# A change to a kernel

A Trainium2 kernel in raw Bass. Each change is traced through the code before it is run; then its result is given, and at the end why.

## The inputs

From the reference program:

~~~python
kernel_name = 'mk_xattn_seq_d1_seqx_r4_dbc7b7'
~~~

The reference program's inputs, by name, type and shape:

~~~text
x: float32 [16, 128, 320]
ctx_2048: float32 [16, 128, 512]
L0_xattn_to_q_w: float32 [320, 320]
L0_xattn_to_k_w: float32 [512, 320]
L0_xattn_to_v_w: float32 [512, 320]
L0_xattn_to_k_object_w: float32 [512, 320]
L0_xattn_to_v_object_w: float32 [512, 320]
L0_xattn_to_k_others_w: float32 [512, 320]
L0_xattn_to_v_others_w: float32 [512, 320]
L0_xattn_to_k_ip_w: float32 [512, 320]
L0_xattn_to_v_ip_w: float32 [512, 320]
L0_xattn_to_out_w: float32 [320, 320]
L0_xattn_to_out_b: float32 [320]
~~~

## The kernel

This version passes the check below. Parts that the changes do not touch are left out, as marked.

~~~python
from contextlib import ExitStack
import numpy as np
import concourse.bass as bass
from concourse import mybir
F32 = mybir.dt.float32
F32R = mybir.dt.float32r
BF16 = mybir.dt.bfloat16
ALU = mybir.AluOpType
ACT = mybir.ActivationFunctionType
AX_X = mybir.AxisListType.X
B, S, C, CA = 16, 128, 320, 512
H, HD = 20, 16
G = 4
N_TXT, N_OBJ, N_OTH = 77, 4, 4
N_IP = S - N_TXT - N_OBJ - N_OTH
N_BIG = N_TXT + N_IP
N_SML = N_OBJ
PAIRS = B // 2
T2 = 2 * S
SCALE = 1.0 / float(np.sqrt(HD))
KC = CA // 128
XC = [128, 128, C - 256]
HT = 4
NT = H // HT
SLOTS_Q = [0, 0, 0, 1, 1, 2]
SLOTS_K = [0, 1, 2, 0, 1, 0]
KS = 16 * len(SLOTS_Q)
HH = H // 2
MS = 3 * G
MR = MS * HH
TERMS_C = [(128, k, i, j) for k in range(2) for i, j in ((0, 0), (0, 1), (1, 0))] + [(128, 2, 0, 0), (XC[2], 2, 1, 0)]
OW = (G + 1) * HD
CHUNKS_01, CHUNK_2 = 0, 1
Q_ORDER, K_ORDER = (CHUNKS_01, CHUNK_2), (CHUNK_2, CHUNKS_01)
RELAY = 12 * 16
N_VDMA = 4 * 16
class Pair:
    def __init__(self, index, parity, use):
        self.i, self.par, self.use = index, parity, use
def pair(i):
    return Pair(i, i % 2, i // 2)
def build(nc, xT, xn, cM, cS, wq, wkt, wvt, wki, wvi, wko, wvo, wkh, wvh, wo, bo, ident_d, krow_d, ind_d, out):
    ctx = ExitStack()
    with ctx:
        def sb(name, shape, dt=F32):
            return ctx.enter_context(nc.sbuf_tensor(name, shape, dt))
        def ps(name, shape):
            return ctx.enter_context(nc.psum_tensor(name, shape, F32))
        def sem(name):
            return ctx.enter_context(nc.semaphore(name))
        wq_then_on = sb("wq_then_on", [128, 3 * C])
        wo_then_res = sb("wo_then_res", [128, 3 * C])
        wq_sb = wq_then_on[:, :].rearrange("p (k n) -> p k n", k=3)
        wo_sb = wo_then_res[:, :].rearrange("p (k n) -> p k n", k=3)
        wk_sb = [sb(f"wk_sb{g}", [128, KC, C]) for g in range(2)]
        wv_sb = [sb(f"wv_sb{g}", [128, KC, C]) for g in range(2)]
# ... lines 57 to 62 left out
        bias = sb("bias", [128, C])
# ... lines 64 to 67 left out
        wq_h = [sb(f"wq_h{k}", [128, 3, C], F32R) for k in range(2)]
        wo_h = [sb(f"wo_h{k}", [128, 3, C], F32R) for k in range(2)]
        wv_h = [[sb(f"wv_h{g}{k}", [128, KC, C], F32R) for k in range(2)] for g in range(2)]
        xT_sb = sb("xT_sb", [128, 2, 3, T2])
        cT_sb = sb("cT_sb", [128, 2, KC, 2 * N_BIG])
# ... lines 73 to 90 left out
        vs_dram = nc.dram_tensor("vs_dram", (PAIRS, 2, 2 * N_SML, C), F32, kind="Internal").ap()
# ... lines 92 to 94 left out
        mT = sb("mT", [MR, 2, 128], BF16)
        pT = wks_then_pT[:, :].rearrange("p (t j s) -> p t j s", t=NT, j=HT)
        rz = sb("rz", [128, 2, HT, G])
        og = wvs_then_og[:, :].rearrange("p (b h g d) -> p b h g d", b=2, h=H, g=G)
        os = vsm_then_os[:, :].rearrange("p (h y d) -> p h y d", h=H, y=2)
        on = wq_then_on[:, 0:2 * 3 * 128].rearrange("p (b n) -> p b n", b=2)
        oT = [sb(f"oT{k}", [128, 2, 3 - k, 128], F32R) for k in range(2)]
        res = wo_then_res[:, 0:2 * C].rearrange("p (b n) -> p b n", b=2)
        ps_s = [ps(f"ps_s{k}", [128, HT, S]) for k in range(2)]
        ps_t = [ps(f"ps_t{k}", [128, HT, S]) for k in range(2)]
        ps_o = [ps(f"ps_o{k}", [128, 512]) for k in range(2)]
        ps_p = [ps(f"ps_p{k}", [128, 512]) for k in range(2)]
        w_ks, w_vs, w_q, w_k, w_v, w_o = (sem(n) for n in ("w_ks", "w_vs", "w_q", "w_k", "w_v", "w_o"))
        consts, zeros, spread_in, krow_in = sem("consts"), sem("zeros"), sem("spread_in"), sem("krow_in")
        w_hi, w_lo, x_hi, x_lo, c_hi, c_lo = (sem(n) for n in ("w_hi", "w_lo", "x_hi", "x_lo", "c_hi", "c_lo"))
        x_in = [sem(f"x_in{p}") for p in range(2)]
        c_in = [sem(f"c_in{p}") for p in range(2)]
        xn_in = [sem(f"xn_in{b}") for b in range(2)]
        casts = sem("casts")
        q_done, k_done, v_done = sem("q_done"), sem("k_done"), sem("v_done")
        q_hi, k_hi, q_rest, k_rest = sem("q_hi"), sem("k_hi"), sem("q_rest"), sem("k_rest")
        q_mid, k_mid, k_small = sem("q_mid"), sem("k_mid"), sem("k_small")
        q_parts, k_parts = sem("q_parts"), sem("k_parts")
        q_st = [sem(f"q_st{p}") for p in range(2)]
        k_st = [sem(f"k_st{p}") for p in range(2)]
        v_put, vip_out = sem("v_put"), sem("vip_out")
        v_in = [sem(f"v_in{p}") for p in range(2)]
        s_done, s_max, m_chain, m_parts = sem("s_done"), sem("s_max"), sem("m_chain"), sem("m_parts")
        mt_done, mt_out, m_st = sem("mt_done"), sem("mt_out"), sem("m_st")
        t_done, t_exp, pv_done = sem("t_done"), sem("t_exp"), sem("pv_done")
        z_inv, o_norm, o_half, o_sum = sem("z_inv"), sem("o_norm"), sem("o_half"), sem("o_sum")
        ot_low, x_low2, o_tail = sem("ot_low"), sem("x_low2"), sem("o_tail")
        ot_done, ot_out, out_done, xb_done, res_done = (
            sem(n) for n in ("ot_done", "ot_out", "out_done", "xb_done", "res_done"))
        stored = [sem(f"stored{b}") for b in range(2)]
        sm_k, sm_v, sm_hi, sm_rest, sm_mid, sm_parts, sm_vout, sm_dram = (
            sem(n) for n in ("sm_k", "sm_v", "sm_hi", "sm_rest", "sm_mid", "sm_parts", "sm_vout", "sm_dram"))
        block = ctx.enter_context(nc.Block())
        @block.sync
        def _(sp):
            xn_v = xn.rearrange("(p b q) n -> p b q n", b=2, q=S)
            out_v = out.rearrange("(p b q) n -> p b q n", b=2, q=S)
            def addresses(i, *tensors):
                if not isinstance(i, int):
                    for t in tensors:
                        sp.snap(i * (t.size() // t.shape[0]) * 4)
            def load_x_turned(i, p):
                sp.dma_start(xT_sb[:, p, :, :], xT[i].rearrange("(k p) t -> p k t", p=128)).then_inc(x_in[p], 16)
            def load_tokens(i, p):
                load_x_turned(i, p)
                sp.dma_start(cT_sb[:, p, :, :], cM[i].rearrange("(k p) t -> p k t", p=128)).then_inc(c_in[p], 16)
            def load_next(q):
                addresses(q.i, xT, cM)
                sp.wait_ge(v_done, 3 * (q.i - 1))
                load_tokens(q.i, q.par)
            def stack(q, parts, slots, to, part_done, done, order):
                for n, c in enumerate(order):
# ... lines 152 to 160 left out
            def stack_q(q):
                stack(q, qp, SLOTS_Q, qst, (q_hi, q_mid, q_parts), q_st, Q_ORDER)
            def stack_k(q):
                sp.wait_ge(k_small, 2 * q.i + 1)
                stack(q, kp_v, SLOTS_K, kst, (k_hi, k_mid, k_parts), k_st, K_ORDER)
            def spread_v(q):
                for g in range(2):
                    k0 = N_BIG + g * N_SML
                    sp.dma_start(vbd[k0:k0 + N_SML, q.par, :, 2 + g, :],
                                 vs_dram[q.i, :, g * N_SML:(g + 1) * N_SML, :].rearrange("b t n -> t b n"))\
                      .then_inc(v_in[q.par], 16)
                sp.wait_ge(vip_out, q.i + 1)
                for b in range(2):
                    sp.dma_start(vbd[N_TXT:N_BIG, q.par, b, 1, :], vip[b * N_IP:(b + 1) * N_IP, :])\
                      .then_inc(v_in[q.par], 16)
            def load_x(a, b):
                sp.dma_start(xn_sb[:, b, :], xn_v[a, b]).then_inc(xn_in[b], 16)
            def store(a, b):
                sp.wait_ge(res_done, 2 * a + b + 1)
                sp.dma_start(out_v[a, b], res[:, b, :]).then_inc(stored[b], 16)
            def step(q, a, first=False):
                if a is not None:
                    if not first:
                        sp.wait_ge(xb_done, 2 * a - 1)
                    load_x(a, 0)
                if q is not None:
                    stack_k(q)
                    stack_q(q)
                if a is not None:
                    if not first:
                        store(a - 1, 1)
                        sp.wait_ge(xb_done, 2 * a)
                    load_x(a, 1)
                if q is not None:
                    if not (isinstance(q.i, int) and q.i < 2):
                        sp.wait_ge(pv_done, 2 * NT * (q.i - 1))
                    spread_v(q)
                if a is not None:
                    store(a, 0)
            load_x_turned(0, 0)
            sp.dma_start(wq_sb[:, :, :], wq.rearrange("(k p) n -> p k n", p=128)).then_inc(w_q, 16)
            sp.dma_start(cS_sb[:, :, :], cS.rearrange("(k p) t -> p k t", p=128)).then_inc(w_ks, 16)
            for g, wk in enumerate((wko, wkh)):
                sp.dma_start(wks_sb[:, g, :, :], wk.rearrange("(k p) n -> p k n", p=128)).then_inc(w_ks, 16)
            sp.dma_start(cT_sb[:, 0, :, :], cM[0].rearrange("(k p) t -> p k t", p=128)).then_inc(c_in[0], 16)
            for g, wk in enumerate((wkt, wki)):
                sp.dma_start(wk_sb[g][:, :, :], wk.rearrange("(k p) n -> p k n", p=128)).then_inc(w_k, 16)
            for g, wv in enumerate((wvo, wvh)):
                sp.dma_start(wvs_sb[:, g, :, :], wv.rearrange("(k p) n -> p k n", p=128)).then_inc(w_vs, 16)
            for g, wv in enumerate((wvt, wvi)):
                sp.dma_start(wv_sb[g][:, :, :], wv.rearrange("(k p) n -> p k n", p=128)).then_inc(w_v, 16)
            load_tokens(1, 1)
            sp.dma_start(wo_sb[:, :, :], wo.rearrange("(k p) n -> p k n", p=128)).then_inc(w_o, 16)
            stack_q(pair(0))
            sp.dma_start(ident[:, :], ident_d).then_inc(consts, 16)
            sp.dma_start(krow_f[:, :], krow_d).then_inc(consts, 16)
            sp.dma_start(bias[:, :], bo.partition_broadcast(128)).then_inc(consts, 16)
            stack_k(pair(0))
            for p in range(2):
                for b in range(2):
                    sp.dma_start(vbd[:, p, b, G, :], ind_d).then_inc(spread_in, 16)
            sp.wait_ge(casts, 4)
            for p in range(2):
                sp.dma_start(kst[p][KS:KS + MS, :, :], krow[:, :].rearrange("r (o t) -> r o t", o=1)
                             .to_broadcast([MS, H, T2])).then_inc(krow_in, 16)
            sp.wait_ge(sm_vout, 2)
            for g in range(2):
                sp.dma_start(vs_dram.rearrange("p b r n -> (p b) r n")[:, g * N_SML:(g + 1) * N_SML, :],
                             vsm[:, g, :]).then_inc(sm_dram, 16)
            sp.wait_ge(sm_dram, 32)
            sp.wait_ge(zeros, 1)
            spread_v(pair(0))
            load_next(pair(2))
            sp.wait_ge(w_lo, 4)
            step(pair(1), 0, first=True)
            load_next(pair(3))
            step(pair(2), 1)
            with sp.Fori(0, (PAIRS - 4) // 2) as j:
                load_next(Pair(4 + 2 * j, 0, 2 + j))
                step(Pair(3 + 2 * j, 1, 1 + j), 2 + 2 * j)
                load_next(Pair(5 + 2 * j, 1, 2 + j))
                step(Pair(4 + 2 * j, 0, 2 + j), 3 + 2 * j)
            step(pair(PAIRS - 1), PAIRS - 2)
            step(None, PAIRS - 1)
            store(PAIRS - 1, 1)
            for b in range(2):
                sp.wait_ge(stored[b], 16 * PAIRS)
        @block.tensor
        def _(pe):
            def q_chunk(q, to, c):
                cols = slice(c * 128, c * 128 + XC[c])
                if isinstance(q.i, int) and q.i == 0:
                    terms = [(wq_sb[0:XC[k], k, cols], xT_sb[0:XC[k], q.par, k, :]) for k in range(3)]
                else:
                    terms = [(wq_h[i][0:rows, k, cols], xT_h[j][0:rows, k, :]) for rows, k, i, j in TERMS_C]
                for n, (w, x) in enumerate(terms):
                    mm = nc.tensor.matmul(to, w, x, start=(n == 0), stop=(n == len(terms) - 1))
                return mm
            def project_q01(q):
                if isinstance(q.i, int) and q.i == 0:
                    pe.wait_ge(w_q, 16)
                    pe.wait_ge(x_in[0], 16)
                else:
                    pe.wait_ge(k_rest, 2 * q.i + 1)
                    pe.wait_ge(x_lo, q.i)
                    pe.wait_ge(x_low2, q.i)
                for c in range(2):
                    mm = q_chunk(q, ps_p[0][:, c * T2:(c + 1) * T2], c)
                mm.then_inc(q_done, 1)
            def project_q2(q):
                if not (isinstance(q.i, int) and q.i == 0):
                    pe.wait_ge(k_rest, 2 * q.i + 2)
                q_chunk(q, ps_p[1][0:XC[2], 0:T2], 2).then_inc(q_done, 1)
            def k_chunk(q, bank, at, c):
                w = XC[c]
                view = ps_p[bank][0:w, at:at + T2].rearrange("p (b t) -> p b t", b=2)
                for g, (t0, n) in enumerate(((0, N_TXT), (N_TXT, N_IP))):
                    rhs = cT_sb[:, q.par, :, 2 * t0:2 * (t0 + n)].rearrange("p k (b t) -> p k b t", b=2)
                    for k in range(KC):
                        mm = nc.tensor.matmul(view[:, :, t0:t0 + n], wk_sb[g][:, k, c * 128:c * 128 + w],
                                              rhs[:, k, :, :], start=(k == 0), stop=(k == KC - 1))
                return mm
            def project_k2(q):
                pe.wait_ge(c_in[q.par], 16 * (q.use + 1))
                if isinstance(q.i, int) and q.i == 0:
                    pe.wait_ge(q_rest, 1)
                else:
                    pe.wait_ge(vip_out, q.i)
                k_chunk(q, 0, 0, 2).then_inc(k_done, 1)
            def project_k01(q, c):
                if c == 0:
                    if isinstance(q.i, int) and q.i == 0:
                        pe.wait_ge(q_rest, 2)
                    else:
                        pe.wait_ge(v_put, 2 * q.i)
                    k_chunk(q, 1, 0, 0)
                else:
                    k_chunk(q, 1, T2, 1).then_inc(k_done, 1)
            def project_v(q, n, part=(0, 1)):
                if 0 in part:
                    if n < 2 and isinstance(q.i, int) and q.i == 0:
                        pe.wait_ge(k_rest, 1 + n)
                    elif n < 2:
                        pe.wait_ge(q_rest, 2 * q.i + 1 + n)
                    else:
                        pe.wait_ge(v_put, 2 * q.i + 1)
                    if n == 0 and not (isinstance(q.i, int) and q.i == 0):
                        pe.wait_ge(c_lo, q.i)
                t0, m = [(0, N_TXT), (N_TXT, N_TXT), (2 * N_TXT, 2 * N_IP)][n]
                if isinstance(q.i, int) and q.i == 0:
                    terms = [(cT_sb[:, 0, k, t0:t0 + m], wv_sb[n // 2][:, k, :]) for k in range(KC)]
                else:
                    terms = [(cT_h[i][:, k, t0:t0 + m], wv_h[n // 2][j][:, k, :])
                             for k in range(KC) for i, j in ((0, 0), (0, 1), (1, 0))]
                half = len(terms) // 2
                for i in range(half * part[0], half * (part[-1] + 1)):
                    mm = nc.tensor.matmul(ps_p[n % 2][0:m, 0:C], *terms[i], start=(i == 0), stop=(i == len(terms) - 1))
                if 1 in part:
                    mm.then_inc(v_done, 1)
# ... lines 320 to 333 left out
            def turn_maxima(a, b):
                n = 2 * a.i + b
                pe.wait_ge(m_parts, n + 1)
                for half in range(2):
                    mm = nc.tensor.matmul(ps_s[1][0:MR, half, :], mp[:, half, :, :, :].rearrange("p a g h -> p (a g h)"),
                                          identb[:, :], start=True, stop=True)
                mm.then_inc(mt_done, 1)
            def exp_tile(a, b, t, fresh, last=False):
                n = 2 * a.i + b
                bank = t_bank(b, 1 + t)
                if last and t < 2:
                    pe.wait_ge(t_exp, NT * n + t - 1)
                    if b == 0 and t == 0:
                        pe.wait_ge(res_done, n - 1)
                elif t >= 2:
                    pe.wait_ge(t_exp, NT * n + t - 1)
                elif not fresh:
                    if t == 1:
                        pe.wait_ge(ot_low, n)
                    elif not (first_pair(a) and b == 1):
                        pe.wait_ge(res_done, n - 1)
                if t == 0:
                    pe.wait_ge(m_st, 16 * (n + 1))
                for j in range(HT):
                    h = t * HT + j
                    mm = nc.tensor.matmul(ps_t[bank][:, j, :], kst[a.par][:, h, b * S:(b + 1) * S],
                                          qst[a.par][:, h, b * S:(b + 1) * S], start=True, stop=True)
                mm.then_inc(t_done, 1)
# ... lines 362 to 375 left out
            def turn_heads(n, b, last=False):
                if last:
                    bank = ps_p[0][:, :]
                    if b == 1:
                        pe.wait_ge(ot_low, n - 1)
                    else:
                        pe.wait_ge(vip_out, PAIRS)
                else:
                    bank = ps_t[t_bank(b, 0)][:, :, :].rearrange("p j t -> p (j t)")
                    pe.wait_ge(t_exp, NT * n)
                pe.wait_ge(o_sum, n)
                for c in range(3):
                    cols = slice(c * 128, (c + 1) * 128)
                    mm = nc.tensor.transpose(bank[:, cols], on[:, 1 - b, cols], ident[:, :])
                mm.then_inc(ot_done, 1)
            def turn_heads_tail(c):
                if c == 0:
                    pe.wait_ge(ot_low, B - 1)
                pe.wait_ge(o_tail, (2, 4, 6)[c])
                cols = slice(c * 128, (c + 1) * 128)
                to = ps_p[0][:, cols] if c < 2 else ps_s[0][:, 0, :]
                mm = nc.tensor.transpose(to, on[:, 1, cols], ident[:, :])
                if c > 0:
                    mm.then_inc(ot_done, 1)
            def output(n, b, last=False):
# ... lines 401 to 408 left out
                for m, (rows, k, i, j) in enumerate(TERMS_C):
                    if last and n == B and k == 2 and TERMS_C[m - 1][1] == 1:
                        pe.wait_ge(ot_low, B + 1)
                    mm = nc.tensor.matmul(bank[:, 0:C], oT[j][0:rows, 1 - b, k, :], wo_h[i][0:rows, k, :],
                                          start=(m == 0), stop=(m == len(TERMS_C) - 1))
                mm.then_inc(out_done, 1)
            def attend(a, b, fresh, nxt, nb):
                n = 2 * a.i + b
                if nxt is not None:
                    if nb == 0:
                        pe.wait_ge(q_st[nxt.par], RELAY * (nxt.use + 1))
                        pe.wait_ge(k_st[nxt.par], RELAY * (nxt.use + 1))
                    score_tile(nxt, nb, 0, False)
                    score_tile(nxt, nb, 1, False)
                for t in range(NT):
                    value_tile(a, b, t, fresh)
                    if t + 2 < NT:
                        exp_tile(a, b, t + 2, fresh)
                        if nxt is not None:
                            score_tile(nxt, nb, t + 2, False)
                if not fresh:
                    output(n, b)
                if nxt is not None:
                    turn_maxima(nxt, nb)
            def step(q, a, first=False, last=False):
                if first:
                    for t in range(2, 4):
                        score_tile(a, 0, t, True)
                    project_k2(q)
                    score_tile(a, 0, 4, True)
                    project_k01(q, 0)
                    pe.wait_ge(casts, 4)
                    turn_maxima(a, 0)
                    project_k01(q, 1)
                elif q is not None:
                    project_k2(q)
                    for c in range(2):
                        project_k01(q, c)
                if first:
                    pe.wait_ge(w_lo, 4)
                    project_q01(q)
                    project_q2(q)
                    pe.wait_ge(krow_in, 32)
                    for t in range(2):
                        exp_tile(a, 0, t, True)
                    pe.wait_ge(spread_in, 64)
                    pe.wait_ge(consts, 48)
                else:
                    turn_heads(2 * a.i, 0)
                    exp_tile(a, 0, 0, False)
                    if q is not None:
                        project_q01(q)
                    exp_tile(a, 0, 1, False)
                    if q is not None:
                        project_q2(q)
                attend(a, 0, first, a, 1)
                if q is not None:
                    project_v(q, 0)
                    if not last:
                        project_v(q, 1)
                turn_heads(2 * a.i + 1, 1)
                if q is not None:
                    project_v(q, 2)
                for t in range(2):
                    exp_tile(a, 1, t, False)
                attend(a, 1, False, q, 0)
            pe.wait_ge(casts, 2)
            for _ in range(9):
                nc.tensor.matmul(ps_t[0][:, :, :], qp[:, 0, 0, 0:128], qp[:, 0, 0:2, :], start=True, stop=True)
            project_q01(pair(0))
            project_q2(pair(0))
            pe.wait_ge(w_ks, 48)
            small_k = ps_s[0][:, :, :].rearrange("p j t -> p (j t)")
            for g in range(2):
                for c in range(3):
# ... lines 484 to 545 left out
        def _(act):
            def q_high(q, c):
                act.wait_ge(q_done, 2 * q.i + 1 + c)
                if c == 0:
                    if not (isinstance(q.i, int) and q.i == 0):
                        act.wait_ge(q_st[1 - q.par], RELAY * (q.use + q.par))
                    nc.scalar.activation(qp[:, 0, 0:2, :].rearrange("p c t -> p (c t)"), ps_p[0][:, :],
                                         ACT.Copy).then_inc(q_hi, 1)
                else:
                    nc.scalar.activation(qp[0:XC[2], 0, 2, :], ps_p[1][0:XC[2], 0:T2], ACT.Copy).then_inc(q_hi, 1)
            def k_small_out(q):
                if not (isinstance(q.i, int) and q.i == 0):
                    act.wait_ge(k_st[1 - q.par], RELAY * (q.use + q.par))
                small = ksm[:, :, :, :, :].rearrange("p a c (i b) r -> p i (a c) b r", b=2)
                nc.scalar.activation(kp[:, :, :, :, N_BIG:S].rearrange("p a c b r -> p (a c) b r"),
                                     small[:, q.i, :, :, :], ACT.Copy).then_inc(k_small, 2)
            def k_high(q, n):
                act.wait_ge(k_done, 2 * q.i + 1 + n)
                if K_ORDER[n] == CHUNKS_01:
                    src = ps_p[1][:, :].rearrange("p (m t) -> p m t", t=S)
                    dst = kp[:, 0, 0:2, :, :].rearrange("p c b t -> p (c b) t")
                    nc.scalar.activation(dst[:, :, 0:N_BIG], src[:, :, 0:N_BIG], ACT.Copy).then_inc(k_hi, 1)
                else:
                    src = ps_p[0][0:XC[2], 0:T2].rearrange("p (m t) -> p m t", t=S)
                    nc.scalar.activation(kp[0:XC[2], 0, 2, :, 0:N_BIG], src[:, :, 0:N_BIG], ACT.Copy).then_inc(k_hi, 1)
            def q_middle(q, c):
                act.wait_ge(q_rest, 2 * q.i + 1 + c)
                rows, cs = (128, slice(0, 2)) if c == 0 else (XC[2], slice(2, 3))
                nc.scalar.activation(qp[0:rows, 1, cs, :], qr[0:rows, cs, :], ACT.Copy).then_inc(q_mid, 1)
            def k_middle(q, n):
                act.wait_ge(k_rest, 2 * q.i + 1 + n)
                rows, cs = (128, slice(0, 2)) if K_ORDER[n] == CHUNKS_01 else (XC[2], slice(2, 3))
                nc.scalar.activation(kp[0:rows, 1, cs, :, 0:N_BIG].rearrange("p c b t -> p (c b) t"),
                                     kr[0:rows, cs, :, :].rearrange("p c b t -> p (c b) t"), ACT.Copy).then_inc(k_mid, 1)
            def v_text(q, b, last=False):
                act.wait_ge(v_done, 3 * q.i + (3 if last else 1 + b))
                nc.scalar.activation(vbd[0:N_TXT, q.par, b, 0, :], ps_p[b][0:N_TXT, 0:C], ACT.Copy).then_inc(v_put, 1)
            def v_image(q, last=False):
                act.wait_ge(v_done, 3 * q.i + (2 if last else 3))
                if not (isinstance(q.i, int) and q.i == 0):
                    act.wait_ge(v_in[1 - q.par], N_VDMA * (q.use + q.par))
                nc.scalar.activation(vip[:, :], ps_p[0][0:2 * N_IP, 0:C], ACT.Copy).then_inc(vip_out, 1)
            def heads_out(n, b, last=False):
                act.wait_ge(ot_done, n)
                flat = ps_p[0][:, :] if last else ps_t[t_bank(b, 0)][:, :, :].rearrange("p j t -> p (j t)")
                dst = oT[0][:, 1 - b, :, :].rearrange("p c t -> p (c t)")
                nc.scalar.activation(dst, flat[:, 0:384], ACT.Copy).then_inc(ot_out, 1)
            def maxima_out(a, b):
                n = 2 * a.i + b
                act.wait_ge(mt_done, n + 1)
                if not (first_pair(a) and b == 0):
                    act.wait_ge(m_st, 16 * n)
                nc.scalar.activation(mT[:, :, :], ps_s[1][0:MR, 0:2, :], ACT.Copy).then_inc(mt_out, 1)
                act.wait_ge(mt_out, n + 1)
                act.dma_start(qst[a.par][KS:KS + MS, :, b * S:(b + 1) * S],
                              mT[:, :, :].rearrange("p f q -> p (f q)")).then_inc(m_st, 16)
            def exponentials(a, b, t, fresh):
                n = 2 * a.i + b
                bank = t_bank(b, 1 + t)
                act.wait_ge(t_done, NT * n + t + 1)
                if not fresh:
                    act.wait_ge(pv_done, NT * (n - 1) + t + 1)
                nc.scalar.activation(pT[:, t, :, :], ps_t[bank][:, :, :], ACT.Exp, scale=SCALE)\
                  .then_inc(t_exp, 1)
            def high_halves(q):
                act.wait_ge(x_in[q.par], 16 * (q.use + 1))
                act.wait_ge(q_done, 2 * q.i)
                nc.scalar.activation(xT_h[0][:, :, :], xT_sb[:, q.par, :, :], ACT.Copy).then_inc(x_hi, 1)
            def high_context(q):
                act.wait_ge(c_in[q.par], 16 * (q.use + 1))
                act.wait_ge(v_done, 3 * q.i)
                nc.scalar.activation(cT_h[0][:, :, :], cT_sb[:, q.par, :, :], ACT.Copy).then_inc(c_hi, 1)
            def attend(a, b, fresh, nxt, nb, middle=None):
                for t in range(2, NT):
                    exponentials(a, b, t, fresh)
                    if t == 3 and middle is not None:
                        q_middle(middle, 1)
                if nxt is not None:
                    maxima_out(nxt, nb)
            def step(q, a, first=False, last=False):
                if q is not None:
                    if not first:
                        high_halves(q)
                        high_context(q)
                    k_small_out(q)
                    k_high(q, 0)
                    k_middle(q, 0)
                    if first:
                        maxima_out(a, 0)
                    k_high(q, 1)
                if not first:
                    heads_out(2 * a.i, 0)
                if q is not None:
                    k_middle(q, 1)
                if not first:
                    exponentials(a, 0, 0, False)
                if q is not None:
                    q_high(q, 0)
                if not first:
                    exponentials(a, 0, 1, False)
                if q is not None:
                    q_middle(q, 0)
                    q_high(q, 1)
                if first:
                    for t in range(2):
                        exponentials(a, 0, t, True)
                attend(a, 0, first, a, 1, q)
                if q is not None:
                    v_text(q, 0)
                    if not last:
                        v_text(q, 1)
                heads_out(2 * a.i + 1, 1)
                exponentials(a, 1, 0, False)
                if q is not None:
                    v_image(q, last)
                exponentials(a, 1, 1, False)
                attend(a, 1, False, q, 0)
            q_high(pair(0), 0)
            q_middle(pair(0), 0)
            q_high(pair(0), 1)
            q_middle(pair(0), 1)
            nc.scalar.activation(wq_h[0][:, :, :], wq_sb[:, :, :], ACT.Copy).then_inc(w_hi, 1)
            act.wait_ge(sm_k, 1)
            small_k = ps_s[0][:, :, :].rearrange("p j t -> p (j t)")
            nc.scalar.activation(ksm[:, 0, :, :, :].rearrange("p c b r -> p (c b r)"), small_k[:, 0:384],
                                 ACT.Copy).then_inc(sm_hi, 1)
            act.wait_ge(sm_parts, 1)
            k_small_out(pair(0))
            k_high(pair(0), 0)
            k_middle(pair(0), 0)
            k_high(pair(0), 1)
            k_middle(pair(0), 1)
            act.wait_ge(w_v, 32)
            for g in range(2):
                nc.scalar.activation(wv_h[g][0][:, :, :], wv_sb[g][:, :, :], ACT.Copy).then_inc(w_hi, 1)
            act.wait_ge(w_o, 16)
            nc.scalar.activation(wo_h[0][:, :, :], wo_sb[:, :, :], ACT.Copy).then_inc(w_hi, 1)
            for g in range(2):
                act.wait_ge(sm_v, g + 1)
                nc.scalar.activation(vsm[:, g, :], ps_o[g][0:B * N_SML, 0:C], ACT.Copy).then_inc(sm_vout, 1)
            act.wait_ge(zeros, 1)
            v_text(pair(0), 0)
            v_text(pair(0), 1)
            v_image(pair(0))
            high_halves(pair(1))
            high_context(pair(1))
            step(pair(1), pair(0), first=True)
            step(pair(2), pair(1))
            with act.Fori(0, (PAIRS - 4) // 2) as j:
                step(Pair(3 + 2 * j, 1, 1 + j), Pair(2 + 2 * j, 0, 1 + j))
                step(Pair(4 + 2 * j, 0, 2 + j), Pair(3 + 2 * j, 1, 1 + j))
            step(pair(PAIRS - 1), pair(PAIRS - 2), last=True)
            a = pair(PAIRS - 1)
            v_text(a, 1, last=True)
            heads_out(B - 2, 0, last=True)
            for b in range(2):
                for t in range(NT):
# ... lines 703 to 706 left out
                    exponentials(a, b, t, False)
            act.wait_ge(ot_done, B)
            nc.scalar.activation(oT[0][:, 1, 0:2, :].rearrange("p c t -> p (c t)"), ps_p[0][:, 0:256],
                                 ACT.Copy).then_inc(ot_out, 1)
            act.wait_ge(ot_done, B + 1)
            nc.scalar.activation(oT[0][:, 1, 2, :], ps_s[0][:, 0, :], ACT.Copy).then_inc(ot_out, 1)
        @block.vector
        def _(dve):
            def q_low(q, c):
                dve.wait_ge(q_hi, 2 * q.i + 1 + c)
                if not (isinstance(q.i, int) and q.i == 0):
                    dve.wait_ge(q_parts, 2 * q.i)
                if c == 0:
                    nc.vector.tensor_tensor(qr[:, 0:2, :].rearrange("p c t -> p (c t)"), ps_p[0][:, :],
                                            qp[:, 0, 0:2, :].rearrange("p c t -> p (c t)"), ALU.subtract).then_inc(q_rest, 1)
                else:
                    nc.vector.tensor_tensor(qr[0:XC[2], 2, :], ps_p[1][0:XC[2], 0:T2], qp[0:XC[2], 0, 2, :],
                                            ALU.subtract).then_inc(q_rest, 1)
            def k_low(q, n):
                dve.wait_ge(k_hi, 2 * q.i + 1 + n)
                if not (isinstance(q.i, int) and q.i == 0):
                    dve.wait_ge(k_parts, 2 * q.i)
                if K_ORDER[n] == CHUNKS_01:
                    src = ps_p[1][:, :].rearrange("p (m t) -> p m t", t=S)
                    hi = kp[:, 0, 0:2, :, :].rearrange("p c b t -> p (c b) t")
                    dst = kr[:, 0:2, :, :].rearrange("p c b t -> p (c b) t")
                    nc.vector.tensor_tensor(dst, src[:, :, 0:N_BIG], hi[:, :, 0:N_BIG], ALU.subtract).then_inc(k_rest, 1)
                else:
                    src = ps_p[0][0:XC[2], 0:T2].rearrange("p (m t) -> p m t", t=S)
                    nc.vector.tensor_tensor(kr[0:XC[2], 2, :, :], src[:, :, 0:N_BIG], kp[0:XC[2], 0, 2, :, 0:N_BIG],
                                            ALU.subtract).then_inc(k_rest, 1)
            def maxima(a, b, t, fresh):
                n = 2 * a.i + b
                dve.wait_ge(s_done, NT * n + t + 1)
                if t == 0 and not fresh:
                    dve.wait_ge(m_parts, n)
                src, hs = ps_s[t % 2], slice(t * HT, (t + 1) * HT)
                nc.vector.tensor_reduce(nm[:, hs, 0:1], src[:, :, 0:N_TXT], AX_X, ALU.max, negate=True)
                nc.vector.tensor_reduce(nm[:, hs, 1:2], src[:, :, N_TXT:N_BIG], AX_X, ALU.max, negate=True)
            def maxima_small(t):
                src, hs = ps_s[t % 2], slice(t * HT, (t + 1) * HT)
                nc.vector.tensor_reduce(nm[:, hs, 2:4], src[:, :, N_BIG:S].rearrange("p j (g t) -> p j g t", g=2),
                                        AX_X, ALU.max, negate=True).then_inc(s_max, 1)
            def split_maxima(a, b, link):
                n = 2 * a.i + b
                nm_v = nm[:, :, :].rearrange("p (h f) g -> p f g h", f=2)
                if link == 0:
                    dve.wait_ge(s_max, NT * (n + 1))
                    nc.vector.tensor_copy(mp[:, :, 0, :, :], nm_v).then_inc(m_chain, 1)
                elif link == 1:
                    dve.wait_ge(m_chain, 3 * n + 1)
                    nc.vector.tensor_tensor(nmr[:, :, :, :], nm_v, mp[:, :, 0, :, :], ALU.subtract).then_inc(m_chain, 1)
                elif link == 2:
                    dve.wait_ge(m_chain, 3 * n + 2)
                    nc.vector.tensor_copy(mp[:, :, 1, :, :], nmr[:, :, :, :]).then_inc(m_chain, 1)
                else:
                    dve.wait_ge(m_chain, 3 * n + 3)
                    nc.vector.tensor_tensor(mp[:, :, 2, :, :], nmr[:, :, :, :], mp[:, :, 1, :, :], ALU.subtract).then_inc(m_parts, 1)
            def heads_of(bank):
                return ps_o[bank][:, 0:HT * OW].rearrange("p (j w) -> p j w", w=OW)
            def invert(a, b, t):
                n = 2 * a.i + b
                bank = (n0(b) + t) % 2
                dve.wait_ge(pv_done, NT * n + t + 1)
                nc.vector.reciprocal(rz[:, bank, :, :], heads_of(bank)[:, :, G * HD:G * HD + G]).then_inc(z_inv, 1)
            def normalise(a, b, t, fresh):
                n = 2 * a.i + b
# ... lines 774 to 781 left out
            def x_low(q):
                low = slice(XC[2], 128)
                dve.wait_ge(x_hi, q.i)
                nc.vector.tensor_tensor(xT_h[0][low, 2, :], xT_sb[low, q.par, 2, :],
                                        xT_h[0][low, 2, :].bitcast(F32), ALU.subtract).then_inc(x_low2, 1)
            def heads_low(n, b, last=False):
                dve.wait_ge(ot_out, n)
                flat = ps_p[0][:, :] if last else ps_t[t_bank(b, 0)][:, :, :].rearrange("p j t -> p (j t)")
                low = slice(XC[2], 128)
                nc.vector.tensor_tensor(oT[1][:, 1 - b, :, :].rearrange("p c t -> p (c t)"), flat[:, 0:256],
                                        oT[0][:, 1 - b, 0:2, :].rearrange("p c t -> p (c t)").bitcast(F32), ALU.subtract)
                nc.vector.tensor_tensor(oT[0][low, 1 - b, 2, :], flat[low, 256:384],
                                        oT[0][low, 1 - b, 2, :].bitcast(F32), ALU.subtract).then_inc(ot_low, 1)
            def sum_tail(t):
                heads = slice(t * HT, (t + 1) * HT)
                if t == 0:
                    dve.wait_ge(ot_done, B - 2)
                dve.wait_ge(o_norm, NT * (B - 1) + t + 1)
                for at in (t * HT,) if t < NT - 1 else (t * HT, H):
                    nc.vector.tensor_reduce(on[:, 1, at * HD:(at + HT) * HD].rearrange("p (h d) -> p h d", d=HD),
                                            og[:, 1, heads, :, :].rearrange("p h g d -> p h d g"), AX_X, ALU.add)\
                      .then_inc(o_tail, 1)
            def result(n, b, last=False):
                dve.wait_ge(out_done, n)
                dve.wait_ge(xb_done, n)
                flat = ps_p[1][:, :] if last else ps_t[t_bank(b, NT + 1)][:, :, :].rearrange("p j t -> p (j t)")
                nc.vector.tensor_tensor(res[:, 1 - b, :], flat[:, 0:C], xb[:, 1 - b, :], ALU.add).then_inc(res_done, 1)
            def attend(a, b, fresh, nxt, nb, low=None):
                if nxt is not None:
                    maxima(nxt, nb, 0, False)
                    maxima_small(0)
                for t in range(NT):
                    ahead = nxt is not None and t + 1 < NT
                    if ahead:
                        maxima(nxt, nb, t + 1, False)
                    tail = nxt is not None and t == NT - 2
                    invert(a, b, t)
                    if ahead:
                        maxima_small(t + 1)
                    if tail:
                        split_maxima(nxt, nb, 0)
                    normalise(a, b, t, fresh)
                    if t == 1 and low is not None:
                        q_low(low, 1)
                    if tail:
                        for link in range(1, 4):
                            split_maxima(nxt, nb, link)
                if not fresh:
                    if b == 1 and not first_pair(a):
                        dve.wait_ge(stored[0], 16 * a.i)
                    if b == 0 and not second_pair(a):
                        dve.wait_ge(stored[1], 16 * (a.i - 1))
                    result(2 * a.i + b, b)
            def step(q, a, first=False):
                if q is not None:
                    if first:
                        for t in range(NT):
                            if t == NT - 1:
                                k_low(q, 0)
                            maxima(a, 0, t, True)
                            maxima_small(t)
                        for link in range(4):
                            split_maxima(a, 0, link)
                        x_low(q)
                        k_low(q, 1)
                    else:
                        x_low(q)
                        k_low(q, 0)
                        k_low(q, 1)
                if not first:
                    heads_low(2 * a.i, 0)
                if q is not None:
                    q_low(q, 0)
                attend(a, 0, first, a, 1, q)
                heads_low(2 * a.i + 1, 1)
                attend(a, 1, False, q, 0)
            small_k = ps_s[0][:, :, :].rearrange("p j t -> p (j t)")
            nc.vector.memset(qp[:, 0, 0:2, :], 0.0).then_inc(casts, 1)
            nc.vector.memset(small_k, 0.0).then_inc(casts, 1)
            for c in range(2):
                q_low(pair(0), c)
            dve.wait_ge(sm_hi, 1)
            nc.vector.tensor_tensor(ksr.rearrange("p c b r -> p (c b r)"), small_k[:, 0:384],
                                    ksm[:, 0, :, :, :].rearrange("p c b r -> p (c b r)"), ALU.subtract).then_inc(sm_rest, 1)
            dve.wait_ge(sm_rest, 1)
            nc.vector.tensor_copy(ksm[:, 1, :, :, :], ksr).then_inc(sm_mid, 1)
            dve.wait_ge(sm_mid, 1)
            nc.vector.tensor_tensor(ksm[:, 2, :, :, :], ksr, ksm[:, 1, :, :, :], ALU.subtract).then_inc(sm_parts, 1)
            for c in range(2):
                k_low(pair(0), c)
            dve.wait_ge(w_hi, 4)
            for full, halves in ((wq_sb, wq_h), (wo_sb, wo_h)):
                nc.vector.tensor_tensor(halves[1][:, :, :], full[:, :, :], halves[0][:, :, :].bitcast(F32),
                                        ALU.subtract).then_inc(w_lo, 1)
            for g in range(2):
                nc.vector.tensor_tensor(wv_h[g][1][:, :, :], wv_sb[g][:, :, :], wv_h[g][0][:, :, :].bitcast(F32),
                                        ALU.subtract).then_inc(w_lo, 1)
            dve.wait_ge(consts, 48)
            nc.vector.tensor_copy(identb[:, :], ident[:, :]).then_inc(casts, 1)
            nc.vector.tensor_copy(krow[:, :], krow_f[:, :]).then_inc(casts, 1)
            step(pair(1), pair(0), first=True)
            step(pair(2), pair(1))
            step(pair(3), pair(2))
            with dve.Fori(0, (PAIRS - 4) // 2) as j:
                step(Pair(4 + 2 * j, 0, 2 + j), Pair(3 + 2 * j, 1, 1 + j))
                step(Pair(5 + 2 * j, 1, 2 + j), Pair(4 + 2 * j, 0, 2 + j))
            a = pair(PAIRS - 1)
            for t in range(NT):
                maxima(a, 1, t, False)
                maxima_small(t)
            heads_low(B - 2, 0, last=True)
            for b in range(2):
                for t in range(NT):
                    if t == 0 and b == 0:
                        split_maxima(a, 1, 0)
                        split_maxima(a, 1, 1)
# ... lines 898 to 909 left out
            dve.wait_ge(ot_out, B)
            nc.vector.tensor_tensor(oT[1][:, 1, :, :].rearrange("p c t -> p (c t)"), ps_p[0][:, 0:256],
                                    oT[0][:, 1, 0:2, :].rearrange("p c t -> p (c t)").bitcast(F32),
                                    ALU.subtract).then_inc(ot_low, 1)
            dve.wait_ge(ot_out, B + 1)
            nc.vector.tensor_tensor(oT[0][XC[2]:128, 1, 2, :], ps_s[0][XC[2]:128, 0, :],
                                    oT[0][XC[2]:128, 1, 2, :].bitcast(F32), ALU.subtract).then_inc(ot_low, 1)
            dve.wait_ge(stored[1], 16 * (PAIRS - 1))
            result(B, 0, last=True)
        @block.gpsimd
        def _(pool):
            def sum_groups(n, b):
                pool.wait_ge(o_norm, NT * (n + 1))
                g_v = og[:, b, :, :, :].rearrange("p h (x y) d -> p h x (y d)", x=2)
                s_v = os[:, :, :, :].rearrange("p h y d -> p h (y d)")
                nc.gpsimd.tensor_tensor(s_v, g_v[:, :, 0, :], g_v[:, :, 1, :], ALU.add).then_inc(o_half, 1)
                pool.wait_ge(o_half, n + 1)
                nc.gpsimd.tensor_tensor(on[:, b, 0:C].rearrange("p (h d) -> p h d", d=HD), os[:, :, 0, :], os[:, :, 1, :],
                                        ALU.add)
                nc.gpsimd.tensor_tensor(on[:, b, C:384].rearrange("p (h d) -> p h d", d=HD), os[:, 16:H, 0, :],
                                        os[:, 16:H, 1, :], ALU.add).then_inc(o_sum, 1)
            def add_bias(a, b):
                pool.wait_ge(xn_in[b], 16 * (a + 1))
                nc.gpsimd.tensor_tensor(xb[:, b, :], xn_sb[:, b, :], bias[:, :], ALU.add).then_inc(xb_done, 1)
            def q_split(q, c):
                rows, cs = (128, slice(0, 2)) if c == 0 else (XC[2], slice(2, 3))
                pool.wait_ge(q_mid, 2 * q.i + 1 + c)
                nc.gpsimd.tensor_tensor(qp[0:rows, 2, cs, :], qr[0:rows, cs, :], qp[0:rows, 1, cs, :],
                                        ALU.subtract).then_inc(q_parts, 1)
            def k_split(q):
                for n in range(2):
                    rows, cs = (128, slice(0, 2)) if K_ORDER[n] == CHUNKS_01 else (XC[2], slice(2, 3))
                    def view(x):
                        return x.rearrange("p c b t -> p (c b) t")
                    rest = view(kr[0:rows, cs, :, :])
                    mid = view(kp[0:rows, 1, cs, :, 0:N_BIG])
                    pool.wait_ge(k_mid, 2 * q.i + 1 + n)
                    nc.gpsimd.tensor_tensor(view(kp[0:rows, 2, cs, :, 0:N_BIG]), rest, mid, ALU.subtract).then_inc(k_parts, 1)
            def low_halves(q):
                pool.wait_ge(x_hi, q.i)
                nc.gpsimd.tensor_tensor(xT_h[1][:, :, :], xT_sb[:, q.par, 0:2, :],
                                        xT_h[0][:, 0:2, :].bitcast(F32), ALU.subtract).then_inc(x_lo, 1)
            def low_context(q):
                pool.wait_ge(c_hi, q.i)
                nc.gpsimd.tensor_tensor(cT_h[1][:, :, :], cT_sb[:, q.par, :, :], cT_h[0][:, :, :].bitcast(F32),
                                        ALU.subtract).then_inc(c_lo, 1)
            def finish(a, b):
                n = 2 * a.i + b - 1
                if not (first_pair(a) or (second_pair(a) and b == 0)):
                    pool.wait_ge(ot_done, n - 1)
                    pool.wait_ge(res_done, n - 1)
                sum_groups(n, 1 - b)
                add_bias(a.i - (1 - b), 1 - b)
            def step(q, a, first=False):
                if not first:
                    finish(a, 0)
                if q is not None:
                    low_halves(q)
                    k_split(q)
                    low_context(q)
                    q_split(q, 0)
                    q_split(q, 1)
                finish(a, 1)
            nc.gpsimd.memset(vbd[:, :, :, 0:G, :].rearrange("p q b g n -> p (q b) (g n)"), 0.0).then_inc(zeros, 1)
            for c in range(2):
                q_split(pair(0), c)
            k_split(pair(0))
            pool.wait_ge(consts, 48)
            pool.wait_ge(sm_dram, 32)
            step(pair(1), pair(0), first=True)
            step(pair(2), pair(1))
            step(pair(3), pair(2))
            with pool.Fori(0, (PAIRS - 4) // 2) as j:
                step(Pair(4 + 2 * j, 0, 2 + j), Pair(3 + 2 * j, 1, 1 + j))
                step(Pair(5 + 2 * j, 1, 2 + j), Pair(4 + 2 * j, 0, 2 + j))
            step(None, pair(PAIRS - 1))
            pool.wait_ge(res_done, B - 2)
            add_bias(PAIRS - 1, 1)
def t_bank(b, position):
    return (b * (NT + 2) + position) % 2
def n0(b):
    return b * NT
def first_pair(a):
    return isinstance(a.i, int) and a.i == 0
def second_pair(a):
    return isinstance(a.i, int) and a.i == 1
def kernel(**inputs):
# ... lines 997 to 1004 left out
    def twice(a):
        return np.ascontiguousarray(np.concatenate([a, a[..., 256:C, :]], axis=-2))
# ... lines 1007 to 1030 left out
    for name, a in arrays.items():
        args.append(nc.dram_tensor("in_" + name, a.shape, F32, kind="ExternalInput").ap())
    out = nc.dram_tensor("out_0", (B * S, C), F32, kind="ExternalOutput").ap()
# ... lines 1034 to 1037 left out
~~~

## The check

Each version is built for the chip and then run in the instruction-level simulator with its race detector on. The run must end, and the outputs must be finite and agree with the reference within bounds. A version can fail by a data race, a semaphore race, a deadlock, NaN or inf, wrong values, a read of memory that it has not written, or a refusal by the build. The simulator fills memory that was never written with NaN and refuses most reads of bytes that still belong to an earlier tile. The race detector takes semaphore waits and drains, with what follows from them, as order. Queue order serves between TensorE's matmuls and transposes, except in the row-tile case below; on another engine it does not order a compute instruction's write after an earlier compute instruction's read, whatever the distance. It also counts as data races, when nothing orders them, two engines on one PSUM bank and 32-partition quadrant, reads included; two matmuls from different row tiles of one tiling mode into one bank and quadrant; and two Pool instructions in which different Q7 cores both read or both write the same 16 partitions, the cores being counted from each operand's start partition. A wait on an engine's compute instruction covers its earlier compute instructions. Most reads of SBUF or PSUM bytes last written under another tensor's name are refused, padding included.

## Change 1, to the kernel above

~~~diff
--- before.py
+++ after.py
@@ -110,7 +110,7 @@
         x_in = [sem(f"x_in{p}") for p in range(2)]
         c_in = [sem(f"c_in{p}") for p in range(2)]
         xn_in = [sem(f"xn_in{b}") for b in range(2)]
-        casts = sem("casts")
+        casts, bias_in = sem("casts"), sem("bias_in")
         q_done, k_done, v_done = sem("q_done"), sem("k_done"), sem("v_done")
         q_hi, k_hi, q_rest, k_rest = sem("q_hi"), sem("k_hi"), sem("q_rest"), sem("k_rest")
         q_mid, k_mid, k_small = sem("q_mid"), sem("k_mid"), sem("k_small")
@@ -209,16 +209,16 @@
                 sp.dma_start(wvs_sb[:, g, :, :], wv.rearrange("(k p) n -> p k n", p=128)).then_inc(w_vs, 16)
             for g, wv in enumerate((wvt, wvi)):
                 sp.dma_start(wv_sb[g][:, :, :], wv.rearrange("(k p) n -> p k n", p=128)).then_inc(w_v, 16)
-            load_tokens(1, 1)
-            sp.dma_start(wo_sb[:, :, :], wo.rearrange("(k p) n -> p k n", p=128)).then_inc(w_o, 16)
             stack_q(pair(0))
             sp.dma_start(ident[:, :], ident_d).then_inc(consts, 16)
             sp.dma_start(krow_f[:, :], krow_d).then_inc(consts, 16)
-            sp.dma_start(bias[:, :], bo.partition_broadcast(128)).then_inc(consts, 16)
             stack_k(pair(0))
+            load_tokens(1, 1)
+            sp.dma_start(bias[:, :], bo.partition_broadcast(128)).then_inc(bias_in, 16)
             for p in range(2):
                 for b in range(2):
                     sp.dma_start(vbd[:, p, b, G, :], ind_d).then_inc(spread_in, 16)
+            sp.dma_start(wo_sb[:, :, :], wo.rearrange("(k p) n -> p k n", p=128)).then_inc(w_o, 16)
             sp.wait_ge(casts, 4)
             for p in range(2):
                 sp.dma_start(kst[p][KS:KS + MS, :, :], krow[:, :].rearrange("r (o t) -> r o t", o=1)
@@ -231,7 +231,7 @@
             sp.wait_ge(zeros, 1)
             spread_v(pair(0))
             load_next(pair(2))
-            sp.wait_ge(w_lo, 4)
+            sp.wait_ge(w_lo, 3)
             step(pair(1), 0, first=True)
             load_next(pair(3))
             step(pair(2), 1)
@@ -445,14 +445,14 @@
                     for c in range(2):
                         project_k01(q, c)
                 if first:
-                    pe.wait_ge(w_lo, 4)
+                    pe.wait_ge(w_lo, 3)
                     project_q01(q)
                     project_q2(q)
                     pe.wait_ge(krow_in, 32)
                     for t in range(2):
                         exp_tile(a, 0, t, True)
                     pe.wait_ge(spread_in, 64)
-                    pe.wait_ge(consts, 48)
+                    pe.wait_ge(consts, 32)
                 else:
                     turn_heads(2 * a.i, 0)
                     exp_tile(a, 0, 0, False)
@@ -462,6 +462,8 @@
                     if q is not None:
                         project_q2(q)
                 attend(a, 0, first, a, 1)
+                if first:
+                    pe.wait_ge(w_lo, 4)
                 if q is not None:
                     project_v(q, 0)
                     if not last:
@@ -650,6 +652,9 @@
                     for t in range(2):
                         exponentials(a, 0, t, True)
                 attend(a, 0, first, a, 1, q)
+                if first:
+                    act.wait_ge(w_o, 16)
+                    nc.scalar.activation(wo_h[0][:, :, :], wo_sb[:, :, :], ACT.Copy).then_inc(w_hi, 1)
                 if q is not None:
                     v_text(q, 0)
                     if not last:
@@ -678,8 +683,6 @@
             act.wait_ge(w_v, 32)
             for g in range(2):
                 nc.scalar.activation(wv_h[g][0][:, :, :], wv_sb[g][:, :, :], ACT.Copy).then_inc(w_hi, 1)
-            act.wait_ge(w_o, 16)
-            nc.scalar.activation(wo_h[0][:, :, :], wo_sb[:, :, :], ACT.Copy).then_inc(w_hi, 1)
             for g in range(2):
                 act.wait_ge(sm_v, g + 1)
                 nc.scalar.activation(vsm[:, g, :], ps_o[g][0:B * N_SML, 0:C], ACT.Copy).then_inc(sm_vout, 1)
@@ -722,6 +725,9 @@
                 else:
                     nc.vector.tensor_tensor(qr[0:XC[2], 2, :], ps_p[1][0:XC[2], 0:T2], qp[0:XC[2], 0, 2, :],
                                             ALU.subtract).then_inc(q_rest, 1)
+            def low_half(full, halves):
+                nc.vector.tensor_tensor(halves[1][:, :, :], full[:, :, :], halves[0][:, :, :].bitcast(F32),
+                                        ALU.subtract).then_inc(w_lo, 1)
             def k_low(q, n):
                 dve.wait_ge(k_hi, 2 * q.i + 1 + n)
                 if not (isinstance(q.i, int) and q.i == 0):
@@ -853,6 +859,9 @@
                 if q is not None:
                     q_low(q, 0)
                 attend(a, 0, first, a, 1, q)
+                if first:
+                    dve.wait_ge(w_hi, 4)
+                    low_half(wo_sb, wo_h)
                 heads_low(2 * a.i + 1, 1)
                 attend(a, 1, False, q, 0)
             small_k = ps_s[0][:, :, :].rearrange("p j t -> p (j t)")
@@ -869,14 +878,12 @@
             nc.vector.tensor_tensor(ksm[:, 2, :, :, :], ksr, ksm[:, 1, :, :, :], ALU.subtract).then_inc(sm_parts, 1)
             for c in range(2):
                 k_low(pair(0), c)
-            dve.wait_ge(w_hi, 4)
-            for full, halves in ((wq_sb, wq_h), (wo_sb, wo_h)):
-                nc.vector.tensor_tensor(halves[1][:, :, :], full[:, :, :], halves[0][:, :, :].bitcast(F32),
-                                        ALU.subtract).then_inc(w_lo, 1)
+            dve.wait_ge(w_hi, 1)
+            low_half(wq_sb, wq_h)
             for g in range(2):
-                nc.vector.tensor_tensor(wv_h[g][1][:, :, :], wv_sb[g][:, :, :], wv_h[g][0][:, :, :].bitcast(F32),
-                                        ALU.subtract).then_inc(w_lo, 1)
-            dve.wait_ge(consts, 48)
+                dve.wait_ge(w_hi, 2 + g)
+                low_half(wv_sb[g], wv_h[g])
+            dve.wait_ge(consts, 32)
             nc.vector.tensor_copy(identb[:, :], ident[:, :]).then_inc(casts, 1)
             nc.vector.tensor_copy(krow[:, :], krow_f[:, :]).then_inc(casts, 1)
             step(pair(1), pair(0), first=True)
@@ -974,7 +981,7 @@
             for c in range(2):
                 q_split(pair(0), c)
             k_split(pair(0))
-            pool.wait_ge(consts, 48)
+            pool.wait_ge(bias_in, 16)
             pool.wait_ge(sm_dram, 32)
             step(pair(1), pair(0), first=True)
             step(pair(2), pair(1))
~~~

### Trace

1. The hunks in order.
- `bias_in` is a new semaphore beside `casts`.
- SP: `load_tokens(1, 1)` moves from before `stack_q(pair(0))` to after `stack_k(pair(0))`. The bias load moves after it and increments `bias_in`. The `wo_sb` load moves behind the four `ind_d` loads.
- SP: the wait before the first `step` drops from `w_lo` 4 to 3.
- PE: the wait before `project_q01(q)` drops from `w_lo` 4 to 3, and `consts` 48 becomes 32. A `w_lo` 4 wait is added after the first `attend(a, 0, ...)`.
- ACT: the `w_o` wait and the `wo_h[0]` cast move from the preamble into the first step, after `attend`.
- DVE: `low_half` becomes a helper. The order is now wq (`w_hi` 1), wv0 (2), wv1 (3), with wo (4) in the first step after `attend`. The `consts` wait is 32.
- Pool: `consts` 48 becomes `bias_in` 16.

2. `consts` and `bias_in`. Two DMAs now increment `consts`, `ident` and `krow_f`, for a total of 32. The waiters are PE (32) and DVE (32), both asking for the full sum. The Trainium skill's DMA page says that only the full count shows that all data landed when DMAs share a semaphore, and 32 is that full count. The only printed reader of `bias` is Pool's `add_bias`. It follows `pool.wait_ge(bias_in, 16)`, met by exactly one DMA. PE's `turn_maxima` reads `identb` after `casts` 4, whose DVE producers follow `consts` 32.

3. Numbering of `w_hi` and `w_lo`. ACT increments `w_hi` for wq (1), wv0 (2), wv1 (3) and wo (4, in the first step), all on one engine. DVE waits 1 before wq, 2 and 3 in the `for g` loop, then 4 before `low_half(wo_sb, wo_h)`. Each threshold names the cast whose output is read. `w_lo` then runs wq 1, wv0 2, wv1 3, wo 4. No value can be met by a different increment, since each semaphore has one incrementing engine in fixed order.

4. Does PE read a half before it is written? `project_q01(pair(1))` reads `wq_h[0]` and `wq_h[1]`. `w_lo` 3 covers `w_lo` 1, and through `w_hi` it covers the ACT cast. `project_v(pair(1), n)` reads `wv_h` after the added `w_lo` 4. `output(1, 1)`, at the end of `attend(a, 1, False, q, 0)`, reads `wo_h[0]` and `wo_h[1]` after the same wait; `w_lo` 4 implies `w_hi` 4 and so the cast. `attend(a, 0, first, ...)` has `fresh` true and skips `output`. No earlier reader of `wo_h` is printed.

5. The alias `wo_then_res`: could `res` be written while `wo_sb` is still being read or loaded? The first write is `result(1, 1)` on DVE, into `res[:, 0, :]`. The DMA write is ordered by `w_o` 16, then the ACT cast, then `w_hi` 4 on DVE. The ACT read is ordered by the same `w_hi` 4. DVE's own read in `low_half` needs more than queue order, because the check does not take that for a write after a read. `result` begins with `dve.wait_ge(out_done, 1)`. `out_done` 1 comes from `output(1, 1)`, which follows `pe.wait_ge(w_lo, 4)` on PE, and `w_lo` 4 is the completion of that very `low_half`. The loop is closed by `dve.wait_ge(out_done, n)`.

6. The alias `wq_then_on`: Pool's `sum_groups(0, 0)` writes `on[:, 0, ...]` after `o_norm` reaches NT. Those increments belong to `normalise` (partly left out) on DVE, issued after `low_half(wq_sb, wq_h)`, and a wait on an engine's compute instruction covers its earlier compute instructions. The ACT cast of wq precedes `w_hi` 1. The PE reads of `wq_sb` for pair 0 precede `q_done` 2, which ACT took before the cast.

7. Did the old `w_hi` 4 or `w_lo` 4 order something else? The old wait covered ACT through the wo cast, which stood directly behind the two wv casts. `w_hi` 3 now covers everything through the wv1 cast, so only the wo cast is lost. On SP, `w_lo` 3 stands before `load_x(0, 0)`, which writes `xn_sb`. That declaration is among the omitted lines. What the smaller wait gives up is the ordering against the wo load, cast and subtraction, which touch `wo_then_res` and `wo_h`. The printed view of `wo_then_res` besides wo is `res` alone. SP's `store(0, 0)` waits `res_done` 1 on its own account. On PE, the reuse of `ps_p` by `project_q01` rests on `k_rest` 3 and `project_q2` on `k_rest` 4, with `x_lo` and `x_low2` for the inputs; none of that changed.

8. Deadlock along SP. Before `load_tokens(1, 1)` SP now goes through `stack_q(pair(0))` and `stack_k(pair(0))` (the body of `stack` is partly left out). These wait on `q_hi`, `q_mid`, `q_parts`, `k_small`, `k_hi`, `k_mid` and `k_parts` of pair 0. ACT makes its share before `act.wait_ge(w_v, 32)`, and Pool makes the parts before `bias_in`. Nothing for pair 0 needs `x_in[1]`, `c_in[1]`, bias or wo. The w_v loads are issued earlier still. SP then waits `casts` 4; DVE reaches those after `w_hi` 3 and `consts` 32, neither of which needs wo now. Pool's wait for `bias_in` is met, since SP issues that load without needing Pool beyond `k_split(pair(0))`. `sm_vout` 2 follows the wv casts on ACT.

9. Deadlock in the first step. ACT finishes `attend` with `maxima_out(a, 1)`, needing `mt_done` 2. PE's `turn_maxima(a, 1)` gives that as the last act of its `attend`, ahead of the new `w_lo` 4. It needs `m_parts` 2, which DVE makes at t = NT-2, ahead of its `w_hi` 4. DVE's last `invert` needs `pv_done` 5, which PE issues before `turn_maxima`. `q_low(low, 1)` needs `q_hi`, from ACT's `q_high(q, 1)` before `attend`. ACT then casts wo (`w_hi` 4), DVE subtracts (`w_lo` 4), and PE runs `project_v` and feeds ACT's `v_text` through `v_done`. The chain runs one way. `w_o` 16 comes from SP's load, issued before `casts` 4.

10. `load_tokens(1, 1)`: the readers in slot 1 are `high_halves(pair(1))` after `x_in[1]` 16, `high_context` and `project_k2` after `c_in[1]` 16, `project_k01` behind `project_k2` on PE, and the `x_low`/`low_halves`/`low_context` subtractions behind `x_hi` and `c_hi`. Slot 1 is written next by `load_next(pair(3))`, behind `v_done` 6. The move changes none of these.

11. Names and operands. `low_half` is defined in the vector block before its calls, and `first` is a parameter of all three `step` functions. The moved instructions keep their shapes, SBUF operands and F32R outputs. One semaphore is added; no memory is.

12. Weighing: every moved producer still has a counted wait before its reader. The riskiest access is the DVE write of `res` over `wo_sb` shortly after `low_half` reads it, closed by `dve.wait_ge(out_done, n)` together with PE's `w_lo` 4. The residue is in omitted declarations and `stack`. The forecast is that this version passes.

Verdict before the run: it passes the check (chance of passing: 90 in 100).

### Result

The version passed the check.

## Why change 1 passed

A near version failed with a semaphore race:

~~~text
SemaphoreRace: SP (I-105) increments semaphore 106:consts from 32 to 48 and is not ordered after DVE (I-3073)'s wait for it >= 32, which can be met by SP (I-82) (incremented it to 16), SP (I-83) (incremented it to 32) and also by SP (I-83) (incremented it to 32) and this update: on hardware the wait may pass after either.
~~~

From that version to this one:

~~~diff
--- before.py
+++ after.py
@@ -111,5 +111,5 @@
         c_in = [sem(f"c_in{p}") for p in range(2)]
         xn_in = [sem(f"xn_in{b}") for b in range(2)]
-        casts = sem("casts")
+        casts, bias_in = sem("casts"), sem("bias_in")
         q_done, k_done, v_done = sem("q_done"), sem("k_done"), sem("v_done")
         q_hi, k_hi, q_rest, k_rest = sem("q_hi"), sem("k_hi"), sem("q_rest"), sem("k_rest")
@@ -215,5 +215,5 @@
             stack_k(pair(0))
             load_tokens(1, 1)
-            sp.dma_start(bias[:, :], bo.partition_broadcast(128)).then_inc(consts, 16)
+            sp.dma_start(bias[:, :], bo.partition_broadcast(128)).then_inc(bias_in, 16)
             for p in range(2):
                 for b in range(2):
@@ -453,5 +453,5 @@
                         exp_tile(a, 0, t, True)
                     pe.wait_ge(spread_in, 64)
-                    pe.wait_ge(consts, 48)
+                    pe.wait_ge(consts, 32)
                 else:
                     turn_heads(2 * a.i, 0)
@@ -982,5 +982,5 @@
                 q_split(pair(0), c)
             k_split(pair(0))
-            pool.wait_ge(consts, 48)
+            pool.wait_ge(bias_in, 16)
             pool.wait_ge(sm_dram, 32)
             step(pair(1), pair(0), first=True)
~~~

The change lets DVE cast `ident` and `krow_f` without waiting for the bias, so `dve.wait_ge(consts, 48)` becomes 32. That is sound only if no third DMA that is ordered neither after that wait nor after the increments it counts increments `consts`.

The near version kept the bias load on `consts`. Its message says SP I-105 raises the semaphore from 32 to 48 and is not ordered after DVE's wait (I-3073) for 32. The lines that differ make I-105 the bias load, and I-82 and I-83 likely the `ident` and `krow_f` loads. Issue order on SP does not help: the skill's DMA page says that the engines a DMA runs on finish independently, and that early engine completions of a later DMA can fill the count of an earlier one. So 32 need not have meant that both tables had landed; harm from that on a chip is not run.

`.then_inc(bias_in, 16)` leaves exactly two increments on `consts`, and 32 is their full sum for DVE and PE. Pool, the printed reader of `bias` through `add_bias`, waits for `bias_in` 16, the one bias DMA. In the kernel before the change all three DMAs shared `consts`, but every printed waiter asked for the full 48.

The moved `wo_sb` work is held too: `pe.wait_ge(w_lo, 4)` precedes `output`, and `result` waits for `out_done` before writing `res` over `wo_sb`.

The trace in hindsight. Step 2 decided it: two DMAs on `consts` give 32, both waiters ask for that sum, and one DMA on `bias_in` gives 16. The near run confirms that the bias load's increment there is a race. The recounted values in steps 5, 9 and 10 stand: `out_done` 1, `pv_done` 5, `m_parts` 2, `mt_done` 2, `v_done` 6. The pass settles, for the simulator, the doubts about deadlock in steps 8 and 9 and the `res` alias in step 5. Step 6 rested on `normalise` and step 8 on `stack`, both partly left out; step 4's reading of `output` did too. Step 7 left the declaration of `xn_sb` unseen.

To carry over. When a wait on a semaphore shared by several DMAs is lowered so that it no longer needs one of them, check that this DMA increments another semaphore, or is ordered after that wait or after the increments it counts, and that every remaining wait asks for the full sum of those left or for a count whose uncounted increments are ordered in the same way. Queue order on SP does not make a partial count safe.
